# Attention phase: K evacuation shared between the Scalar and Vector engines, and the router-logit matmuls moved within the M0 bank rotation

A Trainium2 kernel in raw Bass, reviewed for correctness before it was run.

## The reference

~~~python
import numpy as np
import jax
import jax.numpy as jnp
def _softmax(x, axis=-1):
    return jax.nn.softmax(x, axis=axis)
def _gelu(x):
    return jax.nn.gelu(x, approximate=True)
def _silu(x):
    return jax.nn.silu(x)
def _sigmoid(x):
    return jax.nn.sigmoid(x)
def _layernorm(x, axis=-1, eps=1e-05):
    m = jnp.mean(x, axis=axis, keepdims=True)
    v = jnp.var(x, axis=axis, keepdims=True)
    return (x - m) / jnp.sqrt(v + eps)
def _scatter_add(tgt, idx, src, axis=0):
    return tgt.at[idx].add(src)
def _segment_sum(src, seg, n):
    return jax.ops.segment_sum(src, seg, n)
kernel_name = 'mk_adj_ffn_d1_adj_r2_8495fe'
def setup_inputs(seed: int=0):
    np.random.seed(seed)
    _w = jnp.asarray
    def _rec_inputs():
        import jax
        import jax.numpy as jnp
        _gk = jax.random.key(seed)
        x = -0.000929 + 1 * jax.random.normal(jax.random.fold_in(_gk, 1), (128, 128, 128), jnp.float32)
        _w = (1.0 + jnp.arange(128, dtype=jnp.float32)) ** (-0.5)
        _w = _w / _w.mean()
        _pij = jnp.clip(0.0625 * _w[:, None] * _w[None, :], 0.0, 1.0)
        _a = jax.random.uniform(jax.random.fold_in(_gk, 2), (128, 128, 128)) < _pij
        _a = jnp.logical_or(_a, jnp.eye(128, dtype=bool))
        _af = _a.astype(jnp.float32)
        adj = _af
        return (x, adj)
    x, adj = _rec_inputs()
    def _L0_gnn_setup():
        import jax, jax.numpy as jnp
        import numpy as np
        B, N = (1, 2048)
        D_IN, D_OUT, H = (128, 128, 8)
        HD = D_OUT // H
        NEG = -9000000000000000.0
        def _xavier(key, shape):
            lim = np.sqrt(6.0 / (shape[0] + shape[1])).astype(np.float32)
            return jax.random.uniform(key, shape, jnp.float32, -lim, lim)
        key = jax.random.key(seed)
        ks = jax.random.split(key, 8)
        x = jax.random.normal(ks[0], (B, N, D_IN), jnp.float32)
        adj = (jax.random.uniform(ks[1], (B, N, N)) < 0.05).astype(jnp.float32)
        idx = jnp.arange(N)
        adj = adj.at[:, idx, idx].set(1.0)
        Wq = _xavier(ks[2], (D_IN, D_OUT))
        bq = jnp.zeros((D_OUT,), jnp.float32)
        Wk = _xavier(ks[3], (D_IN, D_OUT))
        bk = jnp.zeros((D_OUT,), jnp.float32)
        Wv = _xavier(ks[4], (D_IN, D_OUT))
        bv = jnp.zeros((D_OUT,), jnp.float32)
        Wo = _xavier(ks[5], (D_OUT, D_OUT))
        bo = jnp.zeros((D_OUT,), jnp.float32)
        return dict(x=x, adj=adj, Wq=Wq, bq=bq, Wk=Wk, bk=bk, Wv=Wv, bv=bv, Wo=Wo, bo=bo)
    _L0_gnn_all = _L0_gnn_setup()
    _L0_gnn_in = {k: v for k, v in _L0_gnn_all.items() if k in ('Wq', 'bq', 'Wk', 'bk', 'Wv', 'bv', 'Wo', 'bo')}
    del _L0_gnn_all
    def _L0_ffn_setup():
        import jax, jax.numpy as jnp
        import numpy as np
        B, S, D, F, E, K = (8, 1024, 128, 512, 8, 2)
        key = jax.random.key(seed)
        ks = jax.random.split(key, 10)
        s = 0.02
        return {'x': jax.random.normal(ks[0], (B, S, D), dtype=jnp.float32), 'Wr': jax.random.normal(ks[1], (D, E), dtype=jnp.float32) * s, 'W1s': jax.random.normal(ks[2], (D, F), dtype=jnp.float32) * s, 'b1s': jnp.zeros((F,), dtype=jnp.float32), 'W2s': jax.random.normal(ks[3], (F, D), dtype=jnp.float32) * s, 'b2s': jnp.zeros((D,), dtype=jnp.float32), 'W1p': jax.random.normal(ks[4], (E, D, F), dtype=jnp.float32) * s, 'b1p': jnp.zeros((E, F), dtype=jnp.float32), 'W2p': jax.random.normal(ks[5], (E, F, D), dtype=jnp.float32) * s, 'b2p': jnp.zeros((E, D), dtype=jnp.float32)}
    _L0_ffn_all = _L0_ffn_setup()
    _L0_ffn_in = {k: v for k, v in _L0_ffn_all.items() if k in ('Wr', 'W1s', 'b1s', 'W2s', 'b2s', 'W1p', 'b1p', 'W2p', 'b2p')}
    del _L0_ffn_all
    return {'x': x, 'adj': adj, 'L0_gnn_Wq': _L0_gnn_in['Wq'], 'L0_gnn_bq': _L0_gnn_in['bq'], 'L0_gnn_Wk': _L0_gnn_in['Wk'], 'L0_gnn_bk': _L0_gnn_in['bk'], 'L0_gnn_Wv': _L0_gnn_in['Wv'], 'L0_gnn_bv': _L0_gnn_in['bv'], 'L0_gnn_Wo': _L0_gnn_in['Wo'], 'L0_gnn_bo': _L0_gnn_in['bo'], 'L0_ffn_Wr': _L0_ffn_in['Wr'], 'L0_ffn_W1s': _L0_ffn_in['W1s'], 'L0_ffn_b1s': _L0_ffn_in['b1s'], 'L0_ffn_W2s': _L0_ffn_in['W2s'], 'L0_ffn_b2s': _L0_ffn_in['b2s'], 'L0_ffn_W1p': _L0_ffn_in['W1p'], 'L0_ffn_b1p': _L0_ffn_in['b1p'], 'L0_ffn_W2p': _L0_ffn_in['W2p'], 'L0_ffn_b2p': _L0_ffn_in['b2p']}
def reference(x, adj, L0_gnn_Wq, L0_gnn_bq, L0_gnn_Wk, L0_gnn_bk, L0_gnn_Wv, L0_gnn_bv, L0_gnn_Wo, L0_gnn_bo, L0_ffn_Wr, L0_ffn_W1s, L0_ffn_b1s, L0_ffn_W2s, L0_ffn_b2s, L0_ffn_W1p, L0_ffn_b1p, L0_ffn_W2p, L0_ffn_b2p):
    import jax
    import jax.numpy as jnp
    def _L0_gnn_ref(x, adj, Wq, bq, Wk, bk, Wv, bv, Wo, bo):
        import jax, jax.numpy as jnp
        import numpy as np
        B, N = (1, 2048)
        D_IN, D_OUT, H = (128, 128, 8)
        HD = D_OUT // H
        NEG = -9000000000000000.0
        def _xavier(key, shape):
            lim = np.sqrt(6.0 / (shape[0] + shape[1])).astype(np.float32)
            return jax.random.uniform(key, shape, jnp.float32, -lim, lim)
        b, n, _ = x.shape
        def split_heads(t):
            return t.reshape(b, n, H, HD).transpose(0, 2, 1, 3)
        q = split_heads(x @ Wq + bq)
        k = split_heads(x @ Wk + bk)
        v = split_heads(x @ Wv + bv)
        scores = jnp.einsum('bhqd,bhkd->bhqk', q, k) / np.float32(np.sqrt(HD))
        scores = jnp.where(adj[:, None, :, :] > 0, scores, jnp.float32(NEG))
        attn = jax.nn.softmax(scores, axis=-1)
        out = jnp.einsum('bhqk,bhkd->bhqd', attn, v)
        out = out.transpose(0, 2, 1, 3).reshape(b, n, D_OUT)
        return out @ Wo + bo
    def _L0_ffn_ref(x, Wr, W1s, b1s, W2s, b2s, W1p, b1p, W2p, b2p):
        import jax, jax.numpy as jnp
        import numpy as np
        B, S, D, F, E, K = (8, 1024, 128, 512, 8, 2)
        gelu = lambda t: jax.nn.gelu(t, approximate=False)
        shared = gelu(x @ W1s + b1s) @ W2s + b2s
        rw = jax.nn.softmax(x @ Wr, axis=-1)
        topw, topi = jax.lax.top_k(rw, K)
        topw = topw / jnp.sum(topw, axis=-1, keepdims=True)
        mask = jnp.sum(jax.nn.one_hot(topi, E, dtype=topw.dtype) * topw[..., None], axis=-2)
        h = gelu(jnp.einsum('bsd,edf->bsef', x, W1p) + b1p)
        priv = jnp.einsum('bsef,efd->bsed', h, W2p) + b2p
        routed = jnp.einsum('bsed,bse->bsd', priv, mask)
        return shared + routed
    x = x + _L0_gnn_ref(_layernorm(x, axis=-1), adj, L0_gnn_Wq, L0_gnn_bq, L0_gnn_Wk, L0_gnn_bk, L0_gnn_Wv, L0_gnn_bv, L0_gnn_Wo, L0_gnn_bo)
    x = x + _L0_ffn_ref(_layernorm(x, axis=-1), L0_ffn_Wr, L0_ffn_W1s, L0_ffn_b1s, L0_ffn_W2s, L0_ffn_b2s, L0_ffn_W1p, L0_ffn_b1p, L0_ffn_W2p, L0_ffn_b2p)
    return x
_drawn_inputs = setup_inputs
def setup_inputs(seed=0):
    import zlib
    import numpy as np
    out = dict(_drawn_inputs(seed))
    spreads = {'L0_gnn_bq': (0.0, 0.1),
     'L0_gnn_bk': (0.0, 0.8),
     'L0_gnn_bv': (0.0, 0.1),
     'L0_gnn_bo': (0.0, 0.1),
     'L0_ffn_b1s': (0.0, 0.386),
     'L0_ffn_b2s': (0.0, 0.1),
     'L0_ffn_b1p': (0.0, 0.521),
     'L0_ffn_b2p': (0.0, 0.1)}
    factors = {}
    for name, (base, spread) in spreads.items():
        noise = np.random.default_rng([zlib.crc32(name.encode()), seed]).standard_normal(out[name].shape)
        drawn = base * np.exp(spread * noise) if base else spread * noise
        out[name] = jnp.asarray(drawn.astype(out[name].dtype))
    for name, factor in factors.items():
        out[name] = (out[name] * factor).astype(out[name].dtype)
    return out
~~~

## The kernel before

This version passed the check below.

Parts that the change does not touch are left out, as marked.

~~~python
from contextlib import ExitStack
import concourse.bass as bass
from concourse import mybir
ALU = mybir.AluOpType
ACT = mybir.ActivationFunctionType
AX_X = mybir.AxisListType.X
F32 = mybir.dt.float32
U32 = mybir.dt.uint32
I32 = mybir.dt.int32
F16 = mybir.dt.float16
BF16 = mybir.dt.bfloat16
P = 128
NT = 128
GT = 4
NG = NT // GT
H = 8
HD = 16
VW = 2 * HD
HH = H // 2
NEG = -9000000000000000.0
EPS = 1e-5
E = 8
EA = E + 1
FC = 4
F = FC * P
TOP = 2
SHARED = E
UT = GT * P
WHOLE = TOP * NT * P // UT - E
HALF = UT // 2
NU = WHOLE + (TOP * NT * P - WHOLE * UT) // HALF + E
ROW = P + 2
REGION = NT * P + UT
assert REGION % P == 0 and (E - 1) * REGION // P + NT <= 2048
BLANK = E * REGION
SENT = NG - 5
KEPT = SENT + 2
SCALE_COLS = (NT + 1) * E
XS = 64.0
WS = 64.0
HS = 16.0
def attention_phase(nc, ctx, d, x_res, x_rows, row_words, logits, rt, row_sent, xT_dram, slots_dram):
    def sb(name, shape, dt=F32):
        return ctx.enter_context(nc.sbuf_tensor(name, shape, dt))
    def ps(name, shape, dt=F32):
        return ctx.enter_context(nc.psum_tensor(name, shape, dt))
    def sem(name):
        return ctx.enter_context(nc.semaphore(name))
# ... lines 49 to 56 left out
    cols = sb("cols", [P, 3])
    parity = sb("parity", [P, 2])
    eq = sb("eq", [P, GT, E])
    key = sb("key", [P, GT])
    pick = rt.pick
    count = pick[:, :, GT]
    qb = sb("qb", [P, 1])
    kb = sb("kb", [P, 2])
    bv_mat = sb("bv_mat", [P, P])
    bo_rows = sb("bo_rows", [P, P])
# ... lines 67 to 71 left out
    QT = sb("QT", [P, 2, GT * P])
    KT = sb("KT", [P, 2, 2, GT * P])
    V = sb("V", [P, 2, GT, H, VW])
# ... lines 75 to 80 left out
    x16 = sb("x16", [P, GT, 2, P], F16)
    xT = sb("xT", [P, 2, 2, GT * P], F16)
    bn1 = sb("bn1", [P, GT, 6])
    mv1 = sb("mv1", [P, 2, GT, 2])
# ... lines 85 to 93 left out
    rden = sb("rden", [P, H])
    S = ps("S", [P, 4, 512])
    PT = ps("PT", [P, HH, P])
    OD = ps("OD", [P, 512])
    ON = ps("ON", [P, 512])
    M0 = ps("M0", [P, 512])
    S_heads = S[:, :, 0:2 * P].rearrange("p r (e k) -> p r e k", e=2)
    RANK = ON[:, H * VW:H * VW + GT * E].rearrange("p (j e) -> p j e", e=E)
    ON_heads = ON[:, 0:H * VW].rearrange("p (h c) -> p h c", h=H)
    consts = sem("consts")
    prep = sem("prep")
    bias_ps = sem("bias_ps")
    x_loaded = [sem("x_loaded0"), sem("x_loaded1")]
    adj_loaded = [sem("adj_loaded0"), sem("adj_loaded1")]
    names = ["bn1_done", "aggr1", "xn_ready", "mask_ready", "bias_added", "xT_ps", "xT_sb", "q_ps", "q_sb",
             "k_ps", "k_sb", "v_ps", "v_sb", "aT_ps", "aT_sb", "out_ps", "x2_done", "bn2_done", "aggr2", "rs1_done", "rs2_done", "ve1_done", "ve2_done", "rows_kept", "xc1_done", "xc2_done",
             "xs2_done", "hi_done", "split_done", "x2T_in", "lg_ps", "lg_sb",
             "top_done", "eq_done", "keyed", "key_done", "pick_done", "rest_done", "rank_ps", "counted", "slot_terms", "slot_ready",
             "s_ps", "max_done", "sub_done", "exp_done", "pt_ps", "pt_sb", "pv_ps", "o_sb", "on_ps", "rec_done", "norm_done"]
    s = {n: sem(n) for n in names}
    def wait(eng, name, count):
        if not (isinstance(count, int) and count <= 0):
            eng.wait_ge(s[name], count)
    def set_up(eng, g):
        if not isinstance(g, int):
            eng.wait_ge(prep, 4)
    def has(g, off=0, n=NG):
        return not isinstance(g, int) or 0 <= g - off < n
    M0_ORDER = [("aT", 2, "aT_sb"), ("lg", 4, "lg_sb"), ("out", 2, "x2_done"), ("xT", -1, "xT_sb"),
                ("Q", -1, "q_sb"), ("K", -1, "k_sb"), ("V", -1, "v_sb")]
    def m0_free(pe, task, g):
        at = [t[0] for t in M0_ORDER].index(task)
        while True:
            at -= 1
            if at < 0:
                at, g = len(M0_ORDER) - 1, g - 1
                if isinstance(g, int) and g < -1:
                    return
            _, off, emptied = M0_ORDER[at]
            if has(g, off):
                wait(pe, emptied, g - off + 1)
                return
    ids_set = sem("ids_set")
    scan_steps = sem("scan_steps")
    xT_stored = [sem("xT_stored0"), sem("xT_stored1")]
    NCONST = 13
# ... lines 140 to 143 left out
    def _(sp):
        for dst, src in ((ident[:], d["ident"]), (parity[:], d["parity"]), (wq[:], d["Wq"]), (wk[:], d["Wk"]),
                         (wv[:], d["Wv"]), (wo[:], d["Wo"]), (wr[:], d["Wr"]),
                         (cols[:, 0:1], d["bq"].unsqueeze(1)), (cols[:, 1:2], d["bk"].unsqueeze(1)),
# ... lines 148 to 160 left out
        def store_xT(g, q):
            wait(sp, "x2T_in", (g + 1) * GT * 16)
            sp.dma_start(xT_dram[bass.ds(g, 1)].rearrange("o p a t -> p o a t"),
                         xT[:, q].unsqueeze(1)).then_inc(xT_stored[q], 16)
        def keep_rows(g):
            wait(sp, "split_done", g + 1)
            sp.dma_start(x_rows[:, bass.ds(g * GT, GT), 0:2 * P], x16[:].rearrange("p j a c -> p j (a c)"))\
                .then_inc(s["rows_kept"], 16)
        def turn_rows(g, q):
            for j in range(GT):
                sp.dma_start_transpose(xT[:, q, :, j * P:(j + 1) * P], x16[:, j].rearrange("p a c -> p (a c)"))\
                    .then_inc(s["x2T_in"], 16)
        load_x(0, 0)
# ... lines 174 to 202 left out
        for g in range(NG - 6, NG):
            store_xT(g, g % 2)
            if g + 1 < NG:
                keep_rows(g + 1)
                turn_rows(g + 1, (g + 1) % 2)
        sp.wait_ge(s["rows_kept"], 16 * NG)
        sp.wait_ge(xT_stored[0], 16 * NG // 2)
        sp.wait_ge(xT_stored[1], 16 * NG // 2)
# ... lines 211 to 225 left out
    def _(pool):
# ... lines 227 to 233 left out
        def norm1(g, q):
            wait(pool, "aggr1", g + 1)
            wait(pool, "xT_ps", g)
            pool.tensor_scalar(ve1[:], mv1[:, q, :, 1], EPS, None, ALU.add).then_inc(s["ve1_done"], 1)
            wait(pool, "ve1_done", g + 1)
            pool.tensor_tensor(rs1[:, q], ve1[:], half[:], ALU.pow).then_inc(s["rs1_done"], 1)
            xg = x_res[:, bass.ds(g * GT, GT), :]
            pool.wait_ge(s["rs1_done"], 1)
            pool.tensor_tensor(xn[:], xg, mv1[:, q, :, 0:1].to_broadcast([P, GT, P]),
                               ALU.subtract).then_inc(s["xc1_done"], 1)
            wait(pool, "rs1_done", g + 1)
            wait(pool, "xc1_done", g + 1)
            pool.tensor_tensor(xn[:], xn[:], rs1[:, q].unsqueeze(2).to_broadcast([P, GT, P]),
                               ALU.mult).then_inc(s["xn_ready"], 1)
            set_up(pool, g)
            wait(pool, "xn_ready", g + 1)
# ... lines 250 to 253 left out
        def split(g):
            wait(pool, "aggr2", g + 1)
            wait(pool, "split_done", g)
            pool.tensor_scalar(ve2[:], mv2[:, :, 1], EPS, 1.0 / (XS * XS), ALU.add, ALU.mult).then_inc(s["ve2_done"], 1)
            wait(pool, "ve2_done", g + 1)
            pool.tensor_tensor(rs2s[:], ve2[:], half[:], ALU.pow).then_inc(s["rs2_done"], 1)
            pool.tensor_tensor(xc2[:], x_res[:, bass.ds(g * GT, GT), :], mv2[:, :, 0:1].to_broadcast([P, GT, P]),
                               ALU.subtract).then_inc(s["xc2_done"], 1)
            wait(pool, "rs2_done", g + 1)
            wait(pool, "xc2_done", g + 1)
            pool.tensor_tensor(xc2[:], xc2[:], rs2s[:].unsqueeze(2).to_broadcast([P, GT, P]),
                               ALU.mult).then_inc(s["xs2_done"], 1)
            set_up(pool, g)
            wait(pool, "x2T_in", g * GT * 16)
            wait(pool, "lg_ps", g - 1)
            if g >= 2:
                pool.wait_ge(xT_stored[g % 2], g // 2 * 16)
            wait(pool, "rows_kept", 16 * g)
            wait(pool, "xs2_done", g + 1)
            pool.tensor_copy(x16[:, :, 0], xc2[:]).then_inc(s["hi_done"], 1)
            wait(pool, "hi_done", g + 1)
            pool.tensor_tensor(x16[:, :, 1], xc2[:], x16[:, :, 0], ALU.subtract).then_inc(s["split_done"], 1)
        def mask(g, q):
            pool.wait_ge(adj_loaded[q], (g // 2 + 1) * 16)
            wait(pool, "s_ps", (g - 1) * GT)
            pool.tensor_scalar(negmask[:, q], adj[:, q], 0.0, NEG, ALU.is_le, ALU.mult).then_inc(s["mask_ready"], 1)
        def scatter(g, j, paced=None):
            if paced is not None and paced < NT:
                wait(pool, "s_ps", paced + 1)
            wait(pool, "slot_ready", g + 1)
            wait(pool, "rows_kept", 16 * (g + 1))
            if g:
                pool.wait_ge(row_sent[j], 16 * g)
            pool.indirect_dma_start(slots_dram, bass.IndirectOffsetOnAxis(ap=rt.pair_slot[:, g * GT + j, 0:1], axis=0),
                                    row_words[:, g * GT + j, :], None).then_inc(row_sent[j], 16)
        mask(0, 0)
        norm1(0, 0)
# ... lines 291 to 293 left out
        for g in range(NG + 3):
            late = has(g, 5) and g < NG
            if late:
                scatter(g - 5, 0, g * GT)
            if has(g, -1):
                mask(g + 1, (g + 1) % 2)
            if late:
                scatter(g - 5, 1, g * GT + 1)
            if has(g, -2):
                norm1(g + 2, g % 2)
            if late:
                scatter(g - 5, 2)
            if has(g, 2):
                split(g - 2)
            if late:
                scatter(g - 5, 3)
    @nc_block.vector
    def _(dve):
        dve.wait_ge(consts, 16 * NCONST)
        dve.wait_ge(prep, 4)
        dve.tensor_scalar(wr64[:], wr[:], WS, None, ALU.mult).then_inc(prep, 1)
        dve.tensor_scalar(bv_mat[:], ones[:], cols[:, 2:3], None, ALU.mult).then_inc(prep, 1)
        dve.tensor_scalar(qb[:], cols[:, 0:1], 0.25, None, ALU.mult).then_inc(prep, 1)
        dve.tensor_scalar(kb[:], parity[:], cols[:, 1:2], None, ALU.mult).then_inc(prep, 1)
        dve.wait_ge(prep, 8)
        dve.tensor_copy(wr16[:, 0], wr64[:]).then_inc(prep, 1)
        dve.wait_ge(prep, 9)
        dve.tensor_tensor(wr16[:, 1], wr64[:], wr16[:, 0], ALU.subtract).then_inc(prep, 1)
        dve.wait_ge(ids_set, 1)
        dve.tensor_scalar(phase, distance, E - 1, None, ALU.bitwise_and).then_inc(scan_steps, 1)
        dve.wait_ge(scan_steps, 1)
        dve.tensor_scalar(rt.later[:], phase, 0.0, None, ALU.is_equal).then_inc(scan_steps, 1)
        dve.wait_ge(scan_steps, 2)
        dve.scalar_tensor_tensor(out=rt.later[:], in0=distance, scalar=float(E), in1=rt.later[:],
                                 op0=ALU.is_ge, op1=ALU.mult).then_inc(scan_steps, 1)
        dve.tensor_copy(rt.before[:], xc2[:, 0]).then_inc(scan_steps, 1)
        dve.memset(rt.ones[:], 1.0).then_inc(scan_steps, 1)
        dve.tensor_scalar(rt.base[:], rt.keys[:], -float(REGION), float(E * REGION), ALU.mult, ALU.add).then_inc(scan_steps, 1)
        dve.wait_ge(scan_steps, 6)
        dve.tensor_scalar(count[:, 0], rt.base[:], 1.0 / P, None, ALU.mult).then_inc(s["counted"], 1)
        dve.wait_ge(bias_ps, 1)
        dve.tensor_tensor(out_bias[:], M0[:, 0:P], bo_rows[:], ALU.add).then_inc(prep, 1)
        def stats1(g, q):
            set_up(dve, g)
            dve.wait_ge(x_loaded[q], (g // 2 + 1) * 16 if isinstance(g, int) else (g - q) * 8 + 16)
            wait(dve, "xn_ready", g - 1)
            wait(dve, "aggr1", g)
            for j in range(GT):
                last = dve.bn_stats(bn1[:, j, :], x_res[:, g * GT + j, :])
            last.then_inc(s["bn1_done"], 1)
        def gather1(g, q):
            wait(dve, "bn1_done", g + 1)
            if not isinstance(g, int):
                dve.memset(turn[:], 0.0)
            for j in range(GT):
                last = dve.bn_aggr(mv1[:, q, j, :], bn1[:, j, :])
            last.then_inc(s["aggr1"], 1)
        def residual(g):
            wait(dve, "out_ps", g + 1)
            wait(dve, "bias_added", g + 1)
            xg = x_res[:, bass.ds(g * GT, GT), :]
            dve.tensor_tensor(xg, M0[:, :].rearrange("p (j c) -> p j c", j=GT), xg, ALU.add).then_inc(s["x2_done"], 1)
        def stats2(g):
            set_up(dve, g)
            wait(dve, "x2_done", g + 1)
            wait(dve, "aggr2", g)
            for j in range(GT):
                last = dve.bn_stats(bn2[:, j, :], x_res[:, g * GT + j, :])
            last.then_inc(s["bn2_done"], 1)
        def gather2(g):
            set_up(dve, g)
            wait(dve, "bn2_done", g + 1)
            wait(dve, "xs2_done", g)
            for j in range(GT):
                last = dve.bn_aggr(mv2[:, j, :], bn2[:, j, :])
            last.then_inc(s["aggr2"], 1)
        def normalise(t, g, q, j):
            wait(dve, "on_ps", t + 1)
# ... lines 372 to 374 left out
            if j == 0:
                wait(dve, "aT_ps", g - 1)
            dve.tensor_tensor(attn[:, q, j], ON_heads[:, :, 0:HD], rden[:].unsqueeze(2).to_broadcast([P, H, HD]),
                              ALU.mult).then_inc(s["norm_done"], 1)
        def softmax_shift(t, b):
            wait(dve, "s_ps", t + 1)
# ... lines 381 to 387 left out
        def choose(g, q):
            set_up(dve, g)
            lg = logits[:, bass.ds(g * GT, GT), :]
            top = rt.top1[:, bass.ds(g * GT, GT)]
            keys = rt.keys[:].unsqueeze(1).to_broadcast([P, GT, E])
            wait(dve, "lg_sb", g + 1)
            dve.tensor_reduce(top, lg, AX_X, ALU.max).then_inc(s["top_done"], 1)
            set_up(dve, g)
            wait(dve, "top_done", g + 1)
            dve.tensor_tensor(eq[:], lg, top.unsqueeze(2).to_broadcast([P, GT, E]), ALU.is_equal).then_inc(s["eq_done"], 1)
            wait(dve, "eq_done", g + 1)
            dve.tensor_tensor(eq[:], eq[:], keys, ALU.mult).then_inc(s["keyed"], 1)
            wait(dve, "keyed", g + 1)
            dve.tensor_reduce(key[:], eq[:], AX_X, ALU.max).then_inc(s["key_done"], 1)
# ... lines 402 to 405 left out
            wait(dve, "pick_done", g + 1)
            dve.scalar_tensor_tensor(out=lg, in0=pick[:, q, 0:GT], scalar=-3.0e38, in1=lg,
                                     op0=ALU.mult, op1=ALU.add).then_inc(s["rest_done"], 1)
        def place(g, q, turned):
            wait(dve, "rank_ps", g + 1)
            wait(dve, "on_ps", turned)
            dve.tensor_tensor(eq[:], RANK, pick[:, q, 0:GT], ALU.mult).then_inc(s["slot_terms"], 1)
            with nc.allow_low_precision(reason="whole numbers up to 2048"):
                dve.tensor_reduce(count[:, 1 - q], pick[:, q].rearrange("p j e -> p e j"), AX_X, ALU.add).then_inc(s["counted"], 1)
            set_up(dve, g)
            wait(dve, "slot_terms", g + 1)
            with nc.allow_low_precision(reason="whole numbers below 2 ** 24"):
                dve.tensor_reduce(rt.pair_slot[:, bass.ds(g * GT, GT), 0], eq[:], AX_X, ALU.add).then_inc(s["slot_ready"], 1)
        def step(g, q):
            if isinstance(g, int) and g == -1:
                stats1(0, 0)
                gather1(0, 0)
                stats1(1, 1)
                gather1(1, 1)
                return
            for j in range(GT):
                t = g * GT + j
                if j == 0 and has(g, -2):
                    stats1(g + 2, q)
                if j == 2 and has(g, 2):
                    stats2(g - 2)
                if has(t, 0, NT):
                    softmax_shift(t, j % 2)
                if j == 1 and has(g, 2):
                    residual(g - 2)
                if j == 3 and has(g, 4):
                    place(g - 4, q, min(t - 2, NT) if isinstance(t, int) else t - 2)
                if has(t, 3, NT):
                    normalise(t - 3, g if j == 3 else g - 1, q if j == 3 else 1 - q, (j - 3) % GT)
                if j == 1 and has(g, 4):
                    choose(g - 4, q)
                if j == 0 and has(g, -2):
                    gather1(g + 2, q)
                if j == 2 and has(g, 2):
                    gather2(g - 2)
        pair_blocks(dve, step)
        choose(NG - 1, (NG - 1) % 2)
        place(NG - 1, (NG - 1) % 2, NT)
    @nc_block.scalar
    def _(act):
        act.wait_ge(prep, 8)
        def evac(task, g, q):
            if task == "xT":
                wait(act, "xT_ps", g + 1)
                act.activation(xnT[:], M0[:, :], ACT.Copy).then_inc(s["xT_sb"], 1)
            elif task == "Q":
                wait(act, "q_ps", g + 1)
                act.activation(QT[:, q], M0[:, :], ACT.Identity, bias=qb[:], scale=0.25).then_inc(s["q_sb"], 1)
            elif task == "K":
                wait(act, "k_ps", g + 1)
                act.activation(KT[:, q, 0], M0[:, :], ACT.Identity, bias=kb[:, 0:1], scale=parity[:, 0:1])
                act.activation(KT[:, q, 1], M0[:, :], ACT.Identity, bias=kb[:, 1:2],
                               scale=parity[:, 1:2]).then_inc(s["k_sb"], 1)
            elif task == "V":
                wait(act, "v_ps", g + 1)
                act.activation(V[:, q, :, :, 0:HD].rearrange("p j h c -> p (j h) c"),
                               M0[:, :].rearrange("p (j c) -> p j c", c=HD), ACT.Copy).then_inc(s["v_sb"], 1)
            elif task == "aT":
                wait(act, "aT_ps", g + 1)
                act.activation(attnT[:], M0[:, :], ACT.Copy).then_inc(s["aT_sb"], 1)
            elif task == "lg":
                set_up(act, g)
                wait(act, "lg_ps", g + 1)
                act.activation(logits[:, bass.ds(g * GT, GT), :], M0[:, 0:GT * E].rearrange("p (j e) -> p j e", e=E),
                               ACT.Copy, scale=1.0 / (XS * WS)).then_inc(s["lg_sb"], 1)
        def keep_transposed(t, half):
            wait(act, "pt_ps", 2 * t + half + 1)
            if half == 0:
                wait(act, "pv_ps", t - 1)
            return PT[:, :, :]
        def step(g, q):
            for j in range(GT):
                t = g * GT + j
                b = {0: None, 1: ("lg", g - 4, q), 2: ("xT", g + 1, 1 - q), 3: ("K", g + 1, 1 - q)}[j]
                a = {0: ("aT", g - 2, q), 1: None, 2: ("Q", g + 1, 1 - q), 3: ("V", g + 1, 1 - q)}[j]
                if b and has(b[1]):
                    evac(*b)
                if has(t, 1, NT):
                    act.activation(pT[:, (j - 1) % 2, 0:HH], keep_transposed(t - 1, 0), ACT.Copy).then_inc(s["pt_sb"], 1)
                if a and has(a[1]):
                    evac(*a)
                if has(t, 1, NT):
                    act.activation(pT[:, (j - 1) % 2, HH:H], keep_transposed(t - 1, 1), ACT.Copy).then_inc(s["pt_sb"], 1)
                if has(t, 0, NT):
                    wait(act, "sub_done", t + 1)
                    pr = probs[:, j % 2]
                    act.activation(pr, pr, ACT.Exp).then_inc(s["exp_done"], 1)
                if has(t, 2, NT):
                    wait(act, "pv_ps", t - 1)
                    act.activation(oT[:], OD[:, 0:2 * P].rearrange("p (a t) -> p a t", a=2), ACT.Copy).then_inc(s["o_sb"], 1)
        pair_blocks(act, step)
        evac("lg", NG - 1, (NG - 1) % 2)
    @nc_block.tensor
    def _(pe):
        pe.wait_ge(prep, 8)
        pe.matmul(M0[:, 0:P], bv_mat[:], wo[:], start=True, stop=True).then_inc(bias_ps, 1)
        pe.wait_ge(prep, 11)
        def m0_task(task, g, q, step_g):
            if task == "xT":
                wait(pe, "xn_ready", g + 1)
                m0_free(pe, task, step_g)
                for j in range(GT):
                    mm = pe.transpose(M0[:, j * P:(j + 1) * P], xn[:, j], ident[:])
                mm.then_inc(s["xT_ps"], 1)
            elif task in "QK":
                m0_free(pe, task, step_g)
                mm = pe.matmul(M0[:, :], (wq if task == "Q" else wk)[:], xnT[:], start=True, stop=True)
                mm.then_inc(s["q_ps" if task == "Q" else "k_ps"], 1)
            elif task == "V":
                m0_free(pe, task, step_g)
                for j in range(GT):
                    mm = pe.matmul(M0[:, j * P:(j + 1) * P], xnT[:, j * P:(j + 1) * P], wv[:], start=True, stop=True)
                mm.then_inc(s["v_ps"], 1)
            elif task == "aT":
                wait(pe, "norm_done", (g + 1) * GT)
                m0_free(pe, task, step_g)
                for j in range(GT):
                    mm = pe.transpose(M0[:, j * P:(j + 1) * P], attn[:, q, j].rearrange("p h c -> p (h c)"), ident[:])
                mm.then_inc(s["aT_ps"], 1)
            elif task == "out":
                wait(pe, "aT_sb", g + 1)
                m0_free(pe, task, step_g)
                for j in range(GT):
                    mm = pe.matmul(M0[:, j * P:(j + 1) * P], attnT[:, j * P:(j + 1) * P], wo[:], start=True, stop=True)
                mm.then_inc(s["out_ps"], 1)
            elif task == "lg":
                wait(pe, "x2T_in", (g + 1) * GT * 16)
                m0_free(pe, task, step_g)
                for j in range(GT):
                    for n, (a, b) in enumerate(((0, 0), (0, 1), (1, 0))):
                        mm = pe.matmul(M0[:, j * E:(j + 1) * E], xT[:, q, a, j * P:(j + 1) * P],
                                       wr16[:, b], start=n == 0, stop=n == 2)
                mm.then_inc(s["lg_ps"], 1)
        def rank(g, q, tiles):
            wait(pe, "pick_done", g + 1)
            wait(pe, "counted", g + 1)
            wait(pe, "norm_done", tiles)
            pe.matmul(RANK, rt.before[:], pick[:, q, 0:GT], start=True, stop=False)
            pe.matmul(RANK, rt.ones[:], pick[:, q, GT].unsqueeze(1).to_broadcast([P, GT, E]), start=False, stop=False)
            for j in range(GT - 1):
                mm = pe.matmul(RANK[:, j + 1:GT], rt.ones[:], pick[:, q, j].unsqueeze(1).to_broadcast([P, GT - 1 - j, E]),
                               start=False, stop=j == GT - 2)
            mm.then_inc(s["rank_ps"], 1)
        def step(g, q):
            for j in range(GT):
                t = g * GT + j
                tasks = {0: (None, ("aT", g - 2, q), ("lg", g - 4, q)), 1: (None, ("out", g - 2, q), None),
                         2: (("xT", g + 1, 1 - q), ("Q", g + 1, 1 - q), ("K", g + 1, 1 - q)),
                         3: (None, ("V", g + 1, 1 - q), None)}[j]
                if has(t, 0, NT):
                    if j == 0:
                        wait(pe, "k_sb", g + 1)
                        wait(pe, "mask_ready", g + 1)
                    wait(pe, "sub_done", t)
                    for r in range(4):
                        rows = slice(32 * r, 32 * r + 32)
                        pe.matmul(S_heads[:, r], QT[rows, q, j * P:(j + 1) * P], KT[rows, q, :, j * P:(j + 1) * P],
                                  start=True, stop=False)
                    for r in range(4):
                        mm = pe.matmul(S_heads[:, r], identb[:], negmask[:, q, j].unsqueeze(1).to_broadcast([P, 2, P]),
                                       start=False, stop=True)
                    mm.then_inc(s["s_ps"], 1)
                if j == 3 and has(g, 4):
                    rank(g - 4, q, min(t - 3, NT) if isinstance(t, int) else t - 3)
                if tasks[0] and has(tasks[0][1]):
                    m0_task(*tasks[0], g)
                if has(t, 1, NT):
                    wait(pe, "exp_done", t)
                    wait(pe, "pt_sb", 2 * (t - 1))
                    for h in range(HH):
                        mm = pe.transpose(PT[:, h], probs[:, (j - 1) % 2, h], ident[:])
                    mm.then_inc(s["pt_ps"], 1)
                if has(t, 3, NT):
                    wait(pe, "o_sb", t - 2)
                    wait(pe, "norm_done", t - 3)
                    for a in range(2):
                        mm = pe.transpose(ON[:, a * P:(a + 1) * P], oT[:, a], ident[:])
                    mm.then_inc(s["on_ps"], 1)
                if has(tasks[1][1]):
                    m0_task(*tasks[1], g)
                if has(t, 1, NT):
                    wait(pe, "pt_sb", 2 * (t - 1) + 1)
                    for h in range(HH):
                        mm = pe.transpose(PT[:, h], probs[:, (j - 1) % 2, HH + h], ident[:])
                    mm.then_inc(s["pt_ps"], 1)
                if has(t, 2, NT):
                    vq, vj = (q, j - 2) if j >= 2 else (1 - q, j + 2)
                    if vj == 0:
                        wait(pe, "v_sb", g + 1)
                    wait(pe, "pt_sb", 2 * (t - 1))
                    wait(pe, "o_sb", t - 2)
                    for a in range(2):
                        for r in range(HH):
                            mm = pe.matmul(OD[VW * r:VW * r + VW, a * P:(a + 1) * P], V[:, vq, vj, HH * a + r],
                                           pT[:, j % 2, HH * a + r], start=True, stop=True)
                    mm.then_inc(s["pv_ps"], 1)
                if tasks[2] and has(tasks[2][1]):
                    m0_task(*tasks[2], g)
        pair_blocks(pe, step)
        m0_task("lg", NG - 1, (NG - 1) % 2, NG + 3)
        rank(NG - 1, (NG - 1) % 2, NT)
def router_phase(nc, ctx, d, f, rt, logits, row_words, row_sent, xT_dram, slots_dram):
    def sb(name, shape, dt=F32):
        return ctx.enter_context(nc.sbuf_tensor(name, shape, dt))
    def sem(name):
        return ctx.enter_context(nc.semaphore(name))
    CH = 8
    CT = NT // CH
    eq = f.h16[:, 0, 0].rearrange("p c t -> p (c t)").bitcast(F32).rearrange("p (t e) -> p t e", e=E)
    pick2 = f.h16[:, 0, 1, 0:2].rearrange("p c t -> p (c t)").rearrange("p (t e) -> p t e", e=E)
    counts = f.h16[:, 0, 1, 2:4].rearrange("p c t -> p (c t)").rearrange("p (c t) -> p c t", c=CH)
    m2, key, diff = (sb(f"rt_{n}", [P, NT]) for n in "abc")
    counts1 = rt.pick[:, NG % 2, GT]
    NB = EA * FC + EA
    bias_rows = sb("bias_rows", [NB, P])
    R = f.Y[:, :].rearrange("p b j c -> p b (j c)")
# ... lines 627 to 640 left out
    def _(sp):
# ... lines 642 to 649 left out
        for u in range(2):
            sp.dma_start(f.xT[:, u].unsqueeze(1), xT_dram[u:u + 1].rearrange("o p a t -> p o a t"))\
                .then_inc(f.xT_ready[u], 16)
    @block.scalar
    def _(act):
        for n, parts in enumerate(shared_parts):
            st = f.hid[:, n]
            act.wait_ge(w_loaded[n], 16)
            act.activation(st, st, ACT.Copy, scale=WS).then_inc(w_scaled, 1)
            act.wait_ge(w_scaled, n + 1)
            act.activation(parts[0], st, ACT.Copy).then_inc(w_hi, 1)
# ... lines 661 to 666 left out
    def _(pool):
        for g in range(SENT, KEPT):
# ... lines 669 to 672 left out
            for j in range(GT):
                pool.wait_ge(row_sent[j], 16 * g)
                pool.indirect_dma_start(slots_dram, bass.IndirectOffsetOnAxis(ap=rt.pair_slot[:, g * GT + j, 0:1], axis=0),
                                        row_words[:, g * GT + j, :], None).then_inc(row_sent[j], 16)
        for j in range(GT):
            pool.wait_ge(row_sent[j], 16 * KEPT)
# ... lines 679 to 708 left out
    def _(dve):
# ... lines 710 to 721 left out
        then(dve.tensor_tensor(eq, logits[:], wide(m2[:]), ALU.is_equal))
        then(dve.tensor_tensor(eq, eq, keys, ALU.mult))
        then(dve.tensor_reduce(key[:], eq, AX_X, ALU.max))
        dve.tensor_tensor(pick2, wide(key[:]), keys, ALU.is_equal).then_inc(pick2_ready, 1)
# ... lines 726 to 732 left out
class Ffn:
    def __init__(self, nc, ctx, logits):
        def ps(name, shape, dt=F32):
            return ctx.enter_context(nc.psum_tensor(name, shape, dt))
        def sb(name, shape, dt=F32):
            return ctx.enter_context(nc.sbuf_tensor(name, shape, dt))
# ... lines 739 to 755 left out
    def semaphores(self, nc, ctx, kind):
        def sem(name):
            return ctx.enter_context(nc.semaphore(f"{name}_{kind}"))
# ... lines 759 to 797 left out
    def activate(self, act, u, e, b, w=UT):
        def hi(c):
            act.wait_ge(self.gelu_done, u * FC + c + 1)
            if c == 0 and not (isinstance(u, int) and u < 2):
                act.wait_ge(self.y_ps, u - 1)
            act.activation(self.h16[:, b, 0, c, 0:w], self.hid[:, c, 0:w], ACT.Copy, scale=HS).then_inc(self.hi_done, 1)
        for c in range(FC):
            act.wait_ge(self.z_ps, u * FC + c + 1)
# ... lines 806 to 811 left out
            act.activation(self.hid[:, c, 0:w], self.Z[:, c, 0:w], ACT.Gelu, bias=self.b1[:, e, c:c + 1],
                           scale=1.0 / (XS * WS)).then_inc(self.gelu_done, 1)
        hi(FC - 1)
    def lows(self, dve, u, b, w=UT):
        for c in range(FC):
            dve.wait_ge(self.hi_done, u * FC + c + 1)
            dve.scalar_tensor_tensor(out=self.h16[:, b, 1, c, 0:w], in0=self.hid[:, c, 0:w], scalar=HS,
                                     in1=self.h16[:, b, 0, c, 0:w], op0=ALU.mult, op1=ALU.subtract).then_inc(self.lo_done, 1)
def shared_phase(nc, ctx, d, f, rt, x_res, pair_weight, x_rows, row_words, row_sent, xT_dram, slots_dram):
    def sb(name, shape, dt=F32):
        return ctx.enter_context(nc.sbuf_tensor(name, shape, dt))
    def sem(name):
        return ctx.enter_context(nc.semaphore(name))
    NW = TOP * E
    NS = 4
# ... lines 827 to 830 left out
    FREED = 7
    STAGE = 12
# ... lines 833 to 854 left out
    U = NG
# ... lines 856 to 892 left out
    def _(pool):
# ... lines 894 to 896 left out
        def scatter(t, k):
            j = t % GT
            pool.wait_ge(row_sent[j], 16 * (k * NG + t // GT))
            pool.indirect_dma_start(slots_dram, bass.IndirectOffsetOnAxis(ap=rt.pair_slot[:, t, k:k + 1], axis=0),
                                    row_words[:, t, :], None).then_inc(row_sent[j], 16)
        firsts = NG - KEPT
        seconds = 0
# ... lines 904 to 950 left out
    def _(dve):
# ... lines 952 to 1010 left out
        def split_weight(n):
            hi, lo = w_parts(n)
            dve.wait_ge(w_staged[n % NS], 16 * (n // NS + 1))
            dve.tensor_scalar(hi, stage[:, n % NS], WS, None, ALU.mult).then_inc(w_hi, 1)
            dve.wait_ge(w_hi, n + 1)
            dve.scalar_tensor_tensor(out=lo, in0=stage[:, n % NS], scalar=WS, in1=hi,
                                     op0=ALU.mult, op1=ALU.subtract).then_inc(w_split, 1)
        split = 0
        for u in range(U):
# ... lines 1020 to 1037 left out
def routed_phase(nc, ctx, d, f, x_rows, unit_expert, unit_start, slots_dram, pairs_dram):
    def sem(name):
        return ctx.enter_context(nc.semaphore(name))
    f.semaphores(nc, ctx, "r")
    spare = x_rows[:, :, :].rearrange("p t c -> p (t c)")
    NY = 2
    NIN = 8
    LEAD = 6
# ... lines 1046 to 1056 left out
    U = NU
# ... lines 1058 to 1073 left out
    def _(sp):
        def load(u, n, w, w1, w2):
            if not early(u, LEAD):
                sp.wait_ge(f.back_read, u + 1 - LEAD)
            row = sp.value_load(unit_start[0:1, bass.ds(u, 1)], min_val=0, max_val=BLANK)
            sp.dma_start_transpose(f.xT[:, n, :, 0:w], slot_halves[bass.ds(row, w), 0:2 * P]).then_inc(turned[n], 16)
            sp.dma_start(pair_of[n][:, 0:w // P].unsqueeze(2), slots_dram[bass.ds(row, w), P:P + 1].rearrange("(j p) o -> p j o", p=P),
                         allow_slow_non_contiguous=True)\
# ... lines 1082 to 1143 left out
def combine_phase(nc, ctx, x_res, pair_weight, pairs_dram, out):
    def sem(name):
        return ctx.enter_context(nc.semaphore(name))
    CT = 8
    NB = 3
    y = ctx.enter_context(nc.sbuf_tensor("y_pairs", [P, NB, TOP, CT, P], F32))
# ... lines 1150 to 1181 left out
class Routing:
    def __init__(self, nc, ctx):
        def sb(name, shape, dt=F32):
            return ctx.enter_context(nc.sbuf_tensor(name, shape, dt))
# ... lines 1186 to 1197 left out
def build(nc, d, out):
    xT_dram = nc.dram_tensor("xT_dram", (NG, P, 2, UT), F16).ap()
    slots_dram = nc.dram_tensor("slots_dram", (BLANK + UT, ROW), U32).ap()
    pairs_dram = nc.dram_tensor("pairs_dram", (TOP * NT * P, P), F32).ap()
    with ExitStack() as whole:
        def sb(name, shape, dt=F32, ctx=whole):
            return ctx.enter_context(nc.sbuf_tensor(name, shape, dt))
        x_res = sb("x_res", [P, NT, P])
        pair_weight = sb("pair_weight", [P, NT, TOP])
        with ExitStack() as mid:
# ... lines 1208 to 1211 left out
            row_sent = [mid.enter_context(nc.semaphore(f"row_sent{i}")) for i in range(GT)]
# ... lines 1213 to 1224 left out
_INS = ["x", "adj"] + ["L0_gnn_" + n for n in ("Wq", "bq", "Wk", "bk", "Wv", "bv", "Wo", "bo")] + \
       ["L0_ffn_" + n for n in ("Wr", "W1s", "b1s", "W2s", "b2s", "W1p", "b1p", "W2p", "b2p")]
def kernel(**inputs):
# ... lines 1228 to 1244 left out
    for name, a in arrays.items():
        fed[f"in_{name}_dram"] = a
        d[name.split("_")[-1] if name in _INS else name] = nc.dram_tensor(
            f"in_{name}_dram", a.shape, _mybir.dt.from_np(a.dtype), kind="ExternalInput").ap()
    out = nc.dram_tensor("out_0_dram", (NT, P, P), _mybir.dt.float32, kind="ExternalOutput").ap()
# ... lines 1250 to 1253 left out
~~~

## The change

The change takes load off the Scalar engine in the attention pipeline. The even-head half of K, `KT[:, q, 0]`, is now produced on the Vector engine by `keep_K`, a `tensor_scalar` that applies the same parity scale and bias, while the Scalar engine keeps the odd half; a new semaphore, `k_even`, tells the Tensor engine when the Vector half is done. The logit matmuls of a group move from the first tile of a step to the end of the step before. Their evacuation then opens the next step, and the M0 rotation becomes aT, out, xT, Q, K, V, lg.

~~~diff
--- before.py
+++ after.py
@@ -105,9 +105,9 @@
     bias_ps = sem("bias_ps")
     x_loaded = [sem("x_loaded0"), sem("x_loaded1")]
     adj_loaded = [sem("adj_loaded0"), sem("adj_loaded1")]
     names = ["bn1_done", "aggr1", "xn_ready", "mask_ready", "bias_added", "xT_ps", "xT_sb", "q_ps", "q_sb",
-             "k_ps", "k_sb", "v_ps", "v_sb", "aT_ps", "aT_sb", "out_ps", "x2_done", "bn2_done", "aggr2", "rs1_done", "rs2_done", "ve1_done", "ve2_done", "rows_kept", "xc1_done", "xc2_done",
+             "k_ps", "k_sb", "k_even", "v_ps", "v_sb", "aT_ps", "aT_sb", "out_ps", "x2_done", "bn2_done", "aggr2", "rs1_done", "rs2_done", "ve1_done", "ve2_done", "rows_kept", "xc1_done", "xc2_done",
              "xs2_done", "hi_done", "split_done", "x2T_in", "lg_ps", "lg_sb",
              "top_done", "eq_done", "keyed", "key_done", "pick_done", "rest_done", "rank_ps", "counted", "slot_terms", "slot_ready",
              "s_ps", "max_done", "sub_done", "exp_done", "pt_ps", "pt_sb", "pv_ps", "o_sb", "on_ps", "rec_done", "norm_done"]
     s = {n: sem(n) for n in names}
@@ -118,10 +118,10 @@
         if not isinstance(g, int):
             eng.wait_ge(prep, 4)
     def has(g, off=0, n=NG):
         return not isinstance(g, int) or 0 <= g - off < n
-    M0_ORDER = [("aT", 2, "aT_sb"), ("lg", 4, "lg_sb"), ("out", 2, "x2_done"), ("xT", -1, "xT_sb"),
-                ("Q", -1, "q_sb"), ("K", -1, "k_sb"), ("V", -1, "v_sb")]
+    M0_ORDER = [("aT", 2, "aT_sb"), ("out", 2, "x2_done"), ("xT", -1, "xT_sb"),
+                ("Q", -1, "q_sb"), ("K", -1, "k_sb"), ("V", -1, "v_sb"), ("lg", 3, "lg_sb")]
     def m0_free(pe, task, g):
         at = [t[0] for t in M0_ORDER].index(task)
         while True:
             at -= 1
@@ -347,8 +347,11 @@
                 dve.memset(turn[:], 0.0)
             for j in range(GT):
                 last = dve.bn_aggr(mv1[:, q, j, :], bn1[:, j, :])
             last.then_inc(s["aggr1"], 1)
+        def keep_K(g, q):
+            wait(dve, "k_ps", g + 1)
+            dve.tensor_scalar(KT[:, q, 0], M0[:, :], parity[:, 0:1], kb[:, 0:1], ALU.mult, ALU.add).then_inc(s["k_even"], 1)
         def residual(g):
             wait(dve, "out_ps", g + 1)
             wait(dve, "bias_added", g + 1)
             xg = x_res[:, bass.ds(g * GT, GT), :]
@@ -421,15 +424,18 @@
                 stats1(0, 0)
                 gather1(0, 0)
                 stats1(1, 1)
                 gather1(1, 1)
+                keep_K(0, 0)
                 return
             for j in range(GT):
                 t = g * GT + j
                 if j == 0 and has(g, -2):
                     stats1(g + 2, q)
                 if j == 2 and has(g, 2):
                     stats2(g - 2)
+                if j == 3 and has(g, -1):
+                    keep_K(g + 1, 1 - q)
                 if has(t, 0, NT):
                     softmax_shift(t, j % 2)
                 if j == 1 and has(g, 2):
                     residual(g - 2)
@@ -457,9 +463,8 @@
                 wait(act, "q_ps", g + 1)
                 act.activation(QT[:, q], M0[:, :], ACT.Identity, bias=qb[:], scale=0.25).then_inc(s["q_sb"], 1)
             elif task == "K":
                 wait(act, "k_ps", g + 1)
-                act.activation(KT[:, q, 0], M0[:, :], ACT.Identity, bias=kb[:, 0:1], scale=parity[:, 0:1])
                 act.activation(KT[:, q, 1], M0[:, :], ACT.Identity, bias=kb[:, 1:2],
                                scale=parity[:, 1:2]).then_inc(s["k_sb"], 1)
             elif task == "V":
                 wait(act, "v_ps", g + 1)
@@ -480,9 +485,9 @@
             return PT[:, :, :]
         def step(g, q):
             for j in range(GT):
                 t = g * GT + j
-                b = {0: None, 1: ("lg", g - 4, q), 2: ("xT", g + 1, 1 - q), 3: ("K", g + 1, 1 - q)}[j]
+                b = {0: ("lg", g - 4, q), 1: None, 2: ("xT", g + 1, 1 - q), 3: ("K", g + 1, 1 - q)}[j]
                 a = {0: ("aT", g - 2, q), 1: None, 2: ("Q", g + 1, 1 - q), 3: ("V", g + 1, 1 - q)}[j]
                 if b and has(b[1]):
                     evac(*b)
                 if has(t, 1, NT):
@@ -517,8 +522,9 @@
                 mm = pe.matmul(M0[:, :], (wq if task == "Q" else wk)[:], xnT[:], start=True, stop=True)
                 mm.then_inc(s["q_ps" if task == "Q" else "k_ps"], 1)
             elif task == "V":
                 m0_free(pe, task, step_g)
+                wait(pe, "k_even", g + 1)
                 for j in range(GT):
                     mm = pe.matmul(M0[:, j * P:(j + 1) * P], xnT[:, j * P:(j + 1) * P], wv[:], start=True, stop=True)
                 mm.then_inc(s["v_ps"], 1)
             elif task == "aT":
@@ -553,14 +559,15 @@
             mm.then_inc(s["rank_ps"], 1)
         def step(g, q):
             for j in range(GT):
                 t = g * GT + j
-                tasks = {0: (None, ("aT", g - 2, q), ("lg", g - 4, q)), 1: (None, ("out", g - 2, q), None),
+                tasks = {0: (None, ("aT", g - 2, q), None), 1: (None, ("out", g - 2, q), None),
                          2: (("xT", g + 1, 1 - q), ("Q", g + 1, 1 - q), ("K", g + 1, 1 - q)),
-                         3: (None, ("V", g + 1, 1 - q), None)}[j]
+                         3: (None, ("V", g + 1, 1 - q), ("lg", g - 3, 1 - q))}[j]
                 if has(t, 0, NT):
                     if j == 0:
                         wait(pe, "k_sb", g + 1)
+                        wait(pe, "k_even", g + 1)
                         wait(pe, "mask_ready", g + 1)
                     wait(pe, "sub_done", t)
                     for r in range(4):
                         rows = slice(32 * r, 32 * r + 32)
@@ -606,9 +613,8 @@
                     mm.then_inc(s["pv_ps"], 1)
                 if tasks[2] and has(tasks[2][1]):
                     m0_task(*tasks[2], g)
         pair_blocks(pe, step)
-        m0_task("lg", NG - 1, (NG - 1) % 2, NG + 3)
         rank(NG - 1, (NG - 1) % 2, NT)
 def router_phase(nc, ctx, d, f, rt, logits, row_words, row_sent, xT_dram, slots_dram):
     def sb(name, shape, dt=F32):
         return ctx.enter_context(nc.sbuf_tensor(name, shape, dt))
~~~

## The check

The check is the build for the chip, then a run in the instruction-level simulator with its race detector on. The run must end, and the outputs must be finite and agree with the reference within bounds. The ways it can end:

A. it passes
B. a data race: two accesses to the same memory (SBUF, PSUM or DRAM) that nothing orders, a PSUM bank conflict among them
C. a semaphore race: a wait that different increments can meet, or an increment or clear that is not ordered with a wait and can change what the wait sees
D. deadlock or hang: instructions wait on each other for ever, whether the build finds the cycle, the simulator stops, or the run times out
E. NaN or inf turns up in an output or on the way
F. wrong values: finite, but they differ from the reference by more than the check allows
G. a read of memory that was never written or still holds another tile's data, or an access out of bounds
H. the build refuses the kernel: no space, an operand or instruction that the hardware rules do not allow, or a check of the builder such as low-precision accumulation
I. the chip stops the program with an error

## The review, before the run

**M0 during K (least trusted).** PE writes all 512 columns of M0 over 128 partitions for K and increments `k_ps`. There are now two readers.
- ACT: `wait(act, "k_ps", g + 1)`, then the Identity activation into `KT[:, q, 1]`.
- DVE: `wait(dve, "k_ps", g + 1)`, then `dve.tensor_scalar(KT[:, q, 0], M0[:, :], ...)`.

Both are released by the same increment. ACT does not wait on `k_even`, and DVE does not wait on `k_sb`. ACT reaches K first in j=3, and DVE reaches `keep_K` first in j=3, so they start together for each of the 32 groups.

The bytes do not conflict, since both only read M0 and the two KT halves are disjoint. The bank does: one 2 KiB bank, all four quadrants, two engines. The Trainium skill's PSUM page says two different engines on one bank and quadrant collide even when both only read, raising an error and returning wrong data.

Everywhere else in the shown code, M0 has one reader per fill. `place` also waits `on_ps` so that its RANK read does not meet a transpose into other columns of the ON bank. No such guard exists here. The open question is whether the detector counts read against read.

**After K.** V overwrites M0 only after `k_sb` (through `m0_free`) and `wait(pe, "k_even", g + 1)`. Safe.

**KT.** Scores of group g wait `k_sb` and `k_even` at g+1. Overwriting slot 1-q for group g+1 needs `k_ps` at g+2. PE issues that K after all scores of group g-1, so write-after-read holds.

**`k_even` counts.** `keep_K(0, 0)` runs in step -1. `keep_K(g + 1, 1 - q)` runs for g = 0..30 under `has(g, -1)`. That gives 32 increments from one engine, and the largest wait is 32.

**Deadlock around `keep_K`.** K(g+1) is PE's last work in j=2, before the scores of j=3. DVE waits for those scores anyway, in `softmax_shift` right after `keep_K`. K needs `q_sb`, which ACT gives in j=2. In step -1, `keep_K` follows both `gather1` calls, so `norm1(0)` has its input. No cycle.

**lg move.**
- PE issues lg(g-3) at the end of step g. Slot 1-q has the parity of g-3.
- ACT evacuates lg(g-4) first in step g, so the offsets meet.
- The next aT waits `lg_sb` at g-3 through `m0_free` (lg at step g-1, offset 3), and ACT evacuates lg before aT. lg itself waits `v_sb`, which ACT finishes earlier in j=3.
- The last PE lg is NG-1 in step NG+2, so dropping the tail call is right. ACT's tail `evac("lg", NG - 1, ...)` matches it. There `m0_free` falls back to `lg_sb` ≥ NG-1, met in ACT step NG+2, j=0.

**x2T_in.** lg(g-3) needs `split(g-3)` from Pool step g-1, which needs `gather2(g-3)` from DVE step g-1. Nothing there depends on PE after step g, j=3. `split(g)` still waits `lg_ps` ≥ g-1 before xT is turned over.

**choose and rank.** `choose(g-4)` at j=1 follows ACT's lg at j=0, and `rank(g-4)` follows `choose`. The final `rank` waits `pick_done` at NG. Safe.

**Operands and numerics.** Both pointer scalars are fp32 [P,1], and there is one PSUM tensor input. DVE waits `prep` ≥ 8 before reading its own `kb`. The formula is unchanged, M0·parity + kb, apart from possible rounding. One extra semaphore is far from the limit.

Chances: A 0.33, B 0.56, C 0.02, D 0.04, E 0.01, F 0.02, G 0.01, H 0.01, I 0.00.

Forecast: B.

## The result

The version failed with a data race.

~~~text
PsumBankConflict: PSUM bank conflict (core 0): Activation READ(M0) and the earlier DVE READ(M0) both use PSUM bank 7, partitions 0-31, and nothing orders them: the earlier instruction is DVE instruction #31 and engine Activation is only synchronized with DVE instructions through #22. Two engines may not access one 2048-byte PSUM bank within the same 32-partition quadrant at the same time, reads included and whether or not their bytes overlap (here partitions 0-127 on DVE and 0-127 on Activation): the bank is one single-ported RAM per partition and the hardware does not arbitrate. On trn2 the NEFF runs to completion and NRT reports TRAINIUM_NC_ERROR_TYPE_PSUM_COLLISION (NRT_EXEC_COMPLETED_WITH_ERR, code 1004), a colliding read can return corrupted data and a colliding Activation or DVE write is mostly dropped; measured for every pairing of a PE write, an Activation read or write and a DVE read or write in one block, clean across quadrants and across banks. Order the two with a semaphore wait, or put them on different banks. (neuron-cc's scheduler fences such pairs, in a pass concourse does not run; Tile serializes the accesses to each PSUM bank.)
Prior Instruction I-2046 : DVE TensorScalarPtr wait:S[k_ps]>=1 out=[dt.float32@KT_set:[[2048, 128], [1, 512]]] in=[dt.float32@M0_set:[[512, 128], [1, 512]], dt.float32@parity_set:[[2, 128], [1, 1]], dt.float32@kb_set:[[2, 128], [1, 1]]] op0=AluOpType.mult reverse0=False op1=AluOpType.add reverse1=False apply_transpose=False is_tensor_scalar_addr=False is_scalar_tensor_tensor=False is_tensor_tensor_scan=False negate_second_output=False  update:S[k_even]++1
Current Instruction I-3014 : ACT Activation wait:S[k_ps]>=1 out=[dt.float32@KT_set+512:[[2048, 128], [1, 512]]] in=[dt.float32@M0_set:[[512, 128], [1, 512]], dt.float32@kb_set+1:[[2, 128], [1, 1]], dt.float32@parity_set+1:[[2, 128], [1, 1]], 0] func=ActivationFunctionType.Identity  update:S[k_sb]++1
~~~

## The repair

A later version passed the same check. Against the failing version:

~~~diff
--- before.py
+++ after.py
@@ -458,18 +458,19 @@
         def evac(task, g, q):
             if task == "xT":
                 wait(act, "xT_ps", g + 1)
                 act.activation(xnT[:], M0[:, :], ACT.Copy).then_inc(s["xT_sb"], 1)
             elif task == "Q":
                 wait(act, "q_ps", g + 1)
                 act.activation(QT[:, q], M0[:, :], ACT.Identity, bias=qb[:], scale=0.25).then_inc(s["q_sb"], 1)
             elif task == "K":
                 wait(act, "k_ps", g + 1)
+                wait(act, "k_even", g + 1)
                 act.activation(KT[:, q, 1], M0[:, :], ACT.Identity, bias=kb[:, 1:2],
                                scale=parity[:, 1:2]).then_inc(s["k_sb"], 1)
             elif task == "V":
                 wait(act, "v_ps", g + 1)
                 act.activation(V[:, q, :, :, 0:HD].rearrange("p j h c -> p (j h) c"),
                                M0[:, :].rearrange("p (j c) -> p j c", c=HD), ACT.Copy).then_inc(s["v_sb"], 1)
             elif task == "aT":
                 wait(act, "aT_ps", g + 1)
                 act.activation(attnT[:], M0[:, :], ACT.Copy).then_inc(s["aT_sb"], 1)
~~~

## Why

**The fault.** The change splits the evacuation of K between two engines. The Scalar engine keeps `act.activation(KT[:, q, 1], M0[:, :], ACT.Identity, ...)`. The Vector engine gains `dve.tensor_scalar(KT[:, q, 0], M0[:, :], ...)` in `keep_K`. In the version before, both halves were Scalar activations in one stream, so M0 had one reader during K.

Now both readers wait only for `k_ps` at `g + 1`, which PE's K matmul increments once per group. ACT does not wait on `k_even`, and DVE does not wait on `k_sb`. Nothing puts either read before the other.

M0 is one bank. S takes four banks, and PT, OD and ON take one each. M0 is therefore bank 7, the bank in the message. Both reads cover all 512 columns and partitions 0-127, so they meet in every quadrant. The written halves of KT are disjoint, but that does not help, because the conflict is over the bank being read.

**The numbers in the message.** Both printed instructions carry `S[k_ps]>=1`, so g = 0. That is the prologue: `keep_K(0, 0)` in the Vector engine's step -1, and the K evacuation of group 0 on ACT.

Count the Vector instructions from 1, leaving out waits:
- Fourteen precede the pipeline, from `wr64` to `out_bias`.
- `stats1(0, 0)` adds four, and `gather1(0, 0)` four more, which reaches 22.
- `stats1(1, 1)` and `gather1(1, 1)` reach 30.
- `keep_K(0, 0)` is 31.

Instruction 22 is the last `bn_aggr` of group 0, which increments `aggr1`. Pool's `norm1(0, 0)` waits for it, then come `xn_ready`, the xT transpose, `xnT`, the K matmul and `k_ps`. That chain is what ACT inherits by waiting on `k_ps`. It stops at 22, and the read is 31, as the message says.

The same two lines serve the other 31 groups, so each has the same missing edge. The message reports group 0.

**The repair.** One line is added before the ACT read: `wait(act, "k_even", g + 1)`. `k_even` is incremented by `keep_K` itself when it completes, and only there. The g+1-th increment therefore means DVE has finished its read of M0 for group g. The wait applies to every group, and the whole check passed with it.

This is a cure and not a silencing: the two accesses now run in sequence. DVE still takes one activation's worth of work off ACT, but the two halves no longer run at the same time. What this does to the speed is not shown.

After the repair `k_sb` implies `k_even`. The two PE waits on `k_even`, before V and before the scores, then add no order of their own. They stay in the passing version and do no harm.

**What has nothing to do with it.** The moved logit matmuls, the new `M0_ORDER`, the moved `lg` evacuation and the dropped tail call are unchanged by the repair, and that version passes. A wait by DVE on `k_sb` before `keep_K` would also order the pair in principle; not run.

**What is not settled.** The simulator reports a missing order. The printed evidence does not say how long the two reads would overlap.

## On a chip

Yes: the Trainium skill's PSUM page reports that a ScalarE read and a VectorE read of one bank and quadrant at once raise `PSUM_COLLISION`, end with status 1004, and mostly return wrong data, which here would corrupt K and so the scores. It needs the two reads to overlap in time, which is likely since one `k_ps` increment frees both; this kernel was not run on a chip.

## The review in hindsight

The review named the cause. The deciding step was listing the readers of M0 after K and what releases each: "Both are released by the same increment. ACT does not wait on `k_even`, and DVE does not wait on `k_sb`." It then kept bytes apart from banks: "The bytes do not conflict", but one bank and four quadrants are shared. The message says the same, "reads included and whether or not their bytes overlap".

The question it left open, whether the detector counts read against read, is answered by that message. The code held a hint, which the review cited: `place` waits `on_ps` although RANK and the transposes use different columns of ON.

One small flaw: it placed the meeting in j=3 of both engines "for each of the 32 groups". Group 0, the one that failed, meets on DVE in the step -1 branch, after the two `gather1` calls. Its clearance of the logit move, the `k_even` counts and the deadlock paths agrees with the repaired version passing with those lines unchanged.

## What to carry to other kernels

When work on one PSUM tile is split between ScalarE and VectorE, ask what orders the two engines against each other, and not only each of them against the matmul. Two waits on the same producer semaphore give no such order. Disjoint outputs and read-only inputs do not excuse the pair: the unit is the bank and 32-partition quadrant, reads included. Check that one engine waits on the other's completion, or that the operands lie in different banks, and that the next matmul into a bank waits for every reader of it.
